# A change to a kernel

A Trainium2 kernel in raw Bass. Each change is traced through the code before it is run; then its result is given, and at the end why.

## The inputs

From the reference program:

~~~python
kernel_name = 'mk_adaln_d2_jaxref_r8_f9ac0c'
~~~

The reference program's inputs, by name, type and shape:

~~~text
L0_attn_J: float32 [4, 1024, 128]
L0_attn_W_Q: float32 [128, 128]
L0_attn_W_K: float32 [128, 128]
L0_attn_gamma: float32 [128]
L0_attn_beta: float32 [128]
L0_ffn_gate_w: float32 [8, 128]
L0_ffn_gate_b: float32 [8]
L0_ffn_w1: float32 [8, 128, 512]
L0_ffn_b1: float32 [8, 512]
L0_ffn_w2: float32 [8, 512, 128]
L0_ffn_b2: float32 [8, 128]
L0_c: float32 [4, 128]
L0_wmod: float32 [128, 768]
L1_attn_W_emb: float32 [2048, 128]
L1_attn_W_anchor: float32 [64, 64]
L1_attn_W_out: float32 [128, 1024]
L1_attn_b_out: float32 [128]
L1_ffn_w1_w: float32 [512, 128]
L1_ffn_w1_s: float32 [512]
L1_ffn_w2_w: float32 [512, 128]
L1_ffn_w2_s: float32 [512]
L1_ffn_h1_w: float32 [512, 512]
L1_ffn_h1_s: float32 [512]
L1_ffn_h2_w: float32 [512, 512]
L1_ffn_h2_s: float32 [512]
L1_ffn_w3_w: float32 [128, 512]
L1_ffn_w3_s: float32 [128]
L1_c: float32 [4, 128]
L1_wmod: float32 [128, 768]
~~~

## The kernel

This version passes the check below. Parts that the changes do not touch are left out, as marked.

~~~python
import itertools
from contextlib import ExitStack
import concourse.bass as bass
from concourse import mybir
ALU = mybir.AluOpType
ACT = mybir.ActivationFunctionType
F32 = mybir.dt.float32
F32R = mybir.dt.float32r
I32 = mybir.dt.int32
U32 = mybir.dt.uint32
X = mybir.AxisListType.X
B, N, D = 4, 1024, 128
T = N // 128
# ... lines 14 to 26 left out
NROW = 5
R_GG, R_GBETA, R_GB0, R_C1A1, R_SA1 = range(NROW)
# ... lines 29 to 33 left out
    def __init__(self, sem, jobs, by=1):
        self.sem, self.jobs, self.by = sem, list(jobs), by
# ... lines 36 to 49 left out
        self.sem, self.jobs = sem, list(jobs)
        self.at = {job: i for i, job in enumerate(self.jobs)}
        self.raised = 0
    def done(self, job):
        return self.sem, self.at[job] + 1
# ... lines 55 to 58 left out
def build(nc, ins, out):
    ctx = ExitStack()
    with ctx:
        def sb(name, shape, dt=F32):
            return ctx.enter_context(nc.sbuf_tensor(name, shape, dt))
        def sem(name):
            return ctx.enter_context(nc.semaphore(name))
        def f(ap):
            return ap.bitcast(F32)
        xa = sb("xa", [128, B, T, 128])
# ... lines 69 to 75 left out
        rows = sb("rows", [128, B, NROW, 128])
# ... lines 77 to 109 left out
        LNS = ("L0a", "L0i", "L0b", "L1a", "L1b")
# ... lines 111 to 113 left out
        nmr = {k: sb(f"nmr_{k}", [128, B, T]) for k in ("L0a", "L0b")}
# ... lines 115 to 150 left out
        w_oa = at("w_oa", 94, [128, H, 128])
        a_raw = at("a_raw", 0, [128, H * A])
        oh_f = at("oh_f", 48, [32, 1024])
        tri_f = at("tri_f", 52, [128, 128])
        ones_f = at("ones_f", 53, [128, 128])
        zeros = at("zeros", 54, [128, GT, 128])
        z = at("z", 56, [128, 2, T, 128])
        h0T = at("h0T", 64, [128, 2, G, GW])
        h0 = at("h0", 72, [128, T, 128])
        pm = at("pm", 76, [128, 2, 128])
        pcat = at("pcat", 77, [128, 2, 128])
        zb = at("zb", 80, [128, 2, T, 128])
        h1T = at("h1T", 88, [128, 2, G, GW])
        h1 = at("h1", 96, [128, 2, T, 128])
        wm = at("wm", 80, [128, 2, 768])
        mod = at("mod", 88, [128, 2, 6, 128])
        all_rows = at("all_rows", 96, [128, NROW, 128])
        work = at("work", 99, [128, 4, 128])
        gb_rows = at("gb_rows", 101, [128, 2, 128])
        wkq = at("wkq", 102, [128, 2, 128])
        first_rows = at("first_rows", 103, [128, 2, 128])
        wbuf = at("wbuf", 56, [128, 3, 2, 2, 512], F32R)
        xs = at("xs", 80, [128, 3, GT, 128])
        ysb = at("ysb", 86, [128, 2, GT, 128])
        yT = at("yT", 90, [128, 2, GW])
        ended = at("ended", 72, [128, NT, E])
        ended_at = at("ended_at", 79, [128, NT, E])
        mpick = at("mpick", 73, [128, NT, HC, E])
        mcnt = at("mcnt", 76, [128, E])
        mten = at("mten", 77, [128, 8, NT])
        mcmp = at("mcmp", 78, [128, E, E])
        moved = at("moved", 64, [128, B * TOP_K * T, E])
        movedf = at("movedf", 67, [128, B * TOP_K * T])
        hn = at("hn", 56, [128, T, 128])
        misc = at("misc", 60, [128, 2, GW])
        tmp = at("tmp", 64, [128, 2, GW])
        cmat = at("cmat", 68, [128, AC, 128])
        xb = at("xb", 72, [128, 2, T, 128])
        yb = at("yb", 80, [128, TOP_K, T, 128])
        ps = ctx.enter_context(nc.psum_tensor("ps", [128, 8, 512], F32))
        scratch = nc.dram_tensor("rows_by_batch", (B, NROW * 128), F32, kind="Internal").ap()
        wsplit = nc.dram_tensor("w_split", (E, 128, 2048), F32, kind="Internal").ap()
        disp = nc.dram_tensor("rows_by_expert", (DUMMY + GW, 128), F32, kind="Internal").ap()
        ydisp = nc.dram_tensor("y_by_expert", (NT * GW, 128), F32, kind="Internal").ap()
        gs2, ts, cs, bs, tiles_ = range(G), range(T), range(HC), range(B), range(NT)
        bgs = [(b, g) for b in bs for g in gs2]
        l_mod, l_mod1, l_ln, l_small, l_rows, l_rows1, l_scr, l_ffn, l_emb, l_dummy, l_pad = (sem(n) for n in
            ("mod_loaded", "mod1_loaded", "gamma_beta_loaded", "small_loaded", "rows_loaded", "rows1_loaded", "rows_written",
             "ffn_loaded", "emb_loaded", "dummy_written", "pads_written"))
        l_x = [sem(f"x_loaded{b}") for b in bs]
        l_w = [sem(f"w_loaded{q}") for q in range(4)]
        w_stored = [sem(f"w_stored{q}") for q in range(4)]
        scattered = [sem(f"scattered{b}") for b in bs]
        u_pool, u_silu = sem("consts_made"), sem("silu_made")
# ... lines 205 to 210 stand in the diff
        pe_zT, pe_h0 = Once(sem("pe_zT"), bgs), Once(sem("pe_h0"), bgs)
        pe_gram, pe_P = Once(sem("pe_gram"), bs), Once(sem("pe_P"), bs)
        pe_raw, pe_jn = Once(sem("pe_raw"), bgs), Once(sem("pe_jn"), bgs)
        pe_zbT, pe_h1 = Once(sem("pe_zbT"), bgs), Once(sem("pe_h1"), bgs)
        pe_gate, pe_rank, pe_cnt = Once(sem("pe_gate"), bs), Once(sem("pe_rank"), bs), sem("pe_cnt")
        act_z, act_zb = Once(sem("act_z"), bgs[1:]), Once(sem("act_zb"), bgs[1:])
        dve_z = Once(sem("dve_z"), ["z", "zb"])
        act_h0T, act_h0 = Once(sem("act_h0T"), bgs), Once(sem("act_h0"), bgs)
        act_h1T, act_h1 = Once(sem("act_h1T"), bgs), Once(sem("act_h1"), bgs)
        act_gs, act_th = Once(sem("act_gs"), bs), Once(sem("act_th"), bs)
        dve_var = {k: Once(sem(f"dve_var_{k}"), bs) for k in ("L0a", "L0i", "L0b")}
        dve_nmr = {k: Once(sem(f"dve_nmr_{k}"), bs) for k in ("L0a", "L0b")}
        POOL_ROOTS = {"L0a": 3, "L0i": 2, "L0b": 1}
        pool_rs = {k: Once(sem(f"pool_rs_{k}"), range(n)) for k, n in POOL_ROOTS.items()}
        dve_pm, dve_pcat = Once(sem("dve_pm"), bs), Once(sem("dve_pcat"), bs)
        dve_x1 = Once(sem("dve_x1"), bgs)
        dve_gt, dve_gap, dve_sel, dve_w = (Once(sem(n), bs) for n in ("dve_gt", "dve_gap", "dve_sel", "dve_w"))
        dve_rank, dve_pos = Once(sem("dve_rank"), bs), Once(sem("dve_pos"), bs)
        dve_tot, dve_meta, dve_ypos = Once(sem("dve_tot"), bs), sem("dve_meta"), sem("dve_ypos")
        jcs = [(j, c) for j in tiles_ for c in cs]
        m_w = [sem(f"m_w{s}") for s in range(3)]
        m_x = [sem(f"m_x{s}") for s in range(3)]
        y_stored = [sem(f"y_stored{s}") for s in range(2)]
        mp_x, mp_f, mp_s, mp_y = (Once(sem(n), o) for n, o in
                                  (("mp_x", tiles_), ("mp_f", jcs), ("mp_s", tiles_), ("mp_y", tiles_)))
        ma_hi, ma_gelu, ma_y = (Once(sem(n), o) for n, o in (("ma_hi", tiles_), ("ma_gelu", jcs), ("ma_y", tiles_)))
        md_lo, md_split, md_y = (Once(sem(n), o) for n, o in (("md_lo", tiles_), ("md_split", jcs), ("md_y", tiles_)))
        def loaded(sems, j):
            return sems[j % len(sems)], 16 * (j // len(sems) + 1)
        out_stored = [[sem(f"out_stored{i}{g}") for g in gs2] for i in range(2)]
        gathered = [sem(f"gathered{g}") for g in gs2]
        pe_res = Events(sem("pe_res"), [("A", 0), ("h3T", 0), ("A", 1), ("h3T", 1), ("F", 0), ("F", 1)])
        pe_h2T = Events(sem("pe_h2T"), gs2)
        pe_logits = Events(sem("pe_logits"), ts)
        pe_maxT = Events(sem("pe_maxT"), ts)
        pe_shift = Events(sem("pe_shift"), ts)
        pe_z = Events(sem("pe_z"), ts)
        pe_attnT = Events(sem("pe_attnT"), [(t, h) for t in ts for h in range(2)])
        pe_fin = Events(sem("pe_fin"), ["s"] + [("C", j) for j in range(4)] + [("O", g) for g in gs2])
        def ffn_jobs(g, part):
            if part == "ab":
                return [(g, k, c) for c in cs for k in "ab"]
            return [(g, part)] if part == "y" else [(g, part, c) for c in cs]
        ffn_order = [(0, "ab"), (0, "h1"), (1, "ab"), (0, "h2"), (1, "h1"), (0, "y"), (1, "h2"), (1, "y")]
        pe_ffn = Events(sem("pe_ffn"), [j for o in ffn_order for j in ffn_jobs(*o)])
        act_hi = Events(sem("act_hi"), [(g, c) for g in gs2 for c in cs])
        act_y0 = Events(sem("act_y0"), gs2)
        act_hT = Events(sem("act_hT"), gs2)
        act_maxT = Events(sem("act_maxT"), ts)
        act_exp = Events(sem("act_exp"), ts)
        act_attnT = Events(sem("act_attnT"), [(t, h) for t in ts for h in range(2)])
        act_zs = Events(sem("act_zs"), ["z"])
        act_y = Events(sem("act_y"), [("A", 0), ("A", 1), ("F", 0), ("F", 1)])
        act_h3T = Events(sem("act_h3T"), gs2)
# ... lines 265 to 298 left out
        def z_done(b, g):
            return act_z.done((b, g)) if b or g else dve_z.done("z")
# ... lines 301 to 310 left out
        def over_tiles(row, b, n):
            return rows[:, b, row, :].unsqueeze(1).broadcast_to([128, n, 128])
# ... lines 313 to 316 left out
        def _(sp):
# ... lines 318 to 323 left out
            load(xa[:, 0], by_tile(ins["x"][0]), l_x[0])
            load(wm[:, 1, :], ins["wmod"][:, 768:1536], l_mod1)
            load(gb_rows[0:B, 0, :], ins["gamma"].partition_broadcast(B), l_ln)
            load(gb_rows[0:B, 1, :], ins["beta"].partition_broadcast(B), l_ln)
# ... lines 328 to 331 left out
            for b in range(1, B):
                load(xa[:, b], by_tile(ins["x"][b]), l_x[b])
# ... lines 334 to 337 left out
            for i, s in enumerate((l_rows, l_rows1)):
# ... lines 339 to 404 left out
        @block.gpsimd
        def _(pool):
            gp = nc.gpsimd
            gp.memset(ident[:, :], 0.0).then_inc(u_pool, 1)
            gp.memset(ones[:, :], 1.0).then_inc(u_pool, 1)
            gp.memset(ones_f[:, :], 1.0).then_inc(u_pool, 1)
            gp.memset(neghalf[:, :], -0.5).then_inc(u_pool, 1)
            gp.memset(oh_f[:, :], 0.0).then_inc(u_pool, 1)
            pool.wait_ge(u_pool, 5)
            gp.affine_select(out=ident[:, :], in_=ident[:, :], compare_op=ALU.not_equal, fill=1.0, base=0,
                             pattern=[[-1, 128]], channel_multiplier=1).then_inc(u_pool, 1)
            gp.affine_select(out=tri_f[:, :], in_=ones_f[:, :], compare_op=ALU.is_gt, fill=0.0, base=0,
                             pattern=[[1, 128]], channel_multiplier=-1).then_inc(u_pool, 1)
            for base in (0, -H):
                v = oh_f[:, :].rearrange("p (h a) -> p h a", h=H)
                gp.affine_select(out=v, in_=v, compare_op=ALU.not_equal, fill=1.0, base=base,
                                 pattern=[[-1, H], [0, A]], channel_multiplier=1).then_inc(u_pool, 1)
                pool.wait_ge(u_pool, 8 if base == 0 else 9)
            gp.memset(zeros[:, :, :], 0.0).then_inc(u_pool, 1)
            def rstd(k, b):
                pool.wait_ge(*dve_var[k].done(b))
                gp.tensor_tensor(rs[k][:, b, :], ve[k][:, :], neghalf[:, :], ALU.pow)\
                    .then_inc(*pool_rs[k].raise_(b))
            def scatter(b, part):
                pool.wait_ge(*act_h1.done((b, 1)))
                pool.wait_ge(*dve_pos.done(b))
                for t in part:
                    for k in range(TOP_K):
                        gp.indirect_dma_start(disp, bass.IndirectOffsetOnAxis(pos[:, b, k, t:t + 1].bitcast(U32), 0),
                                              h1[:, b % 2, t, :], None).then_inc(scattered[b], 16)
            done = [0]
            def settled(ins_):
                done[0] += 1
                ins_.then_inc(pool_mod, 1)
                pool.wait_ge(pool_mod, done[0])
            def modulation(l):
                pool.wait_ge(*act_raw.done(l))
                mj = mod[0:B, l].rearrange("p (a j) d -> p j a d", a=2)
                w_ = work[0:B]
                settled(gp.tensor_scalar(mj[:, 1], mj[:, 1], 1.0, None, ALU.add))
                settled(gp.tensor_scalar(w_[:, 0:2, :], mj[:, 2], 0.0, 2.0, ALU.is_ge, ALU.mult))
                settled(gp.tensor_scalar(w_[:, 0:2, :], w_[:, 0:2, :], -1.0, None, ALU.add))
                settled(gp.tensor_tensor(w_[:, 2:4, :], w_[:, 0:2, :], mj[:, 2], ALU.mult))
                settled(gp.tensor_scalar(w_[:, 2:4, :], w_[:, 2:4, :], 0.25, None, ALU.max))
                settled(gp.tensor_tensor(mj[:, 2], w_[:, 0:2, :], w_[:, 2:4, :], ALU.mult))
            r_ = all_rows[0:B]
            rstd("L0a", 0)
            modulation(0)
            pool.wait_ge(l_ln, 32)
            settled(gp.tensor_tensor(r_[:, R_GG, :], mod[0:B, 0, 2, :], gb_rows[0:B, 0, :], ALU.mult))
            gp.tensor_tensor(r_[:, R_GBETA, :], mod[0:B, 0, 2, :], gb_rows[0:B, 1, :], ALU.mult)\
                .then_inc(*pool_rows.raise_(0))
            rstd("L0a", 1)
            modulation(1)
# ... lines 459 to 466 stand in the diff
                for t, k in places:
                    g = t // GT
                    if b and (t, k) == (g * GT, 0):
                        pool.wait_ge(*dve_comb.now(g, b - 1))
                    gp.indirect_dma_start(yb[:, k, t, :], None, ydisp,
                                          bass.IndirectOffsetOnAxis(ypos[:, b, k, t:t + 1].bitcast(U32), 0))\
                        .then_inc(gathered[g], 16)
            def rstd1(k, g, b):
                pool.wait_ge(*var[k].now(g, b))
                gp.tensor_tensor(rs[k][:, 0, g * GT:(g + 1) * GT], ve[k][:, g * GT:(g + 1) * GT], neghalf[:, 0:GT],
                                 ALU.pow).then_inc(*root[k].raise_(g))
            def modulate(g, b):
                pool.wait_ge(*norm["L1a"].now(g, b))
                h = hn[:, g * GT:(g + 1) * GT, :]
                gp.tensor_tensor(h, h, over_tiles(R_C1A1, b, GT), ALU.mult).then_inc(*pool_mul.raise_(g))
                pool.wait_ge(*pool_mul.now(g, b))
                gp.tensor_tensor(h, h, over_tiles(R_SA1, b, GT), ALU.add).then_inc(*pool_h.raise_(g))
            pool.wait_ge(dve_ypos, 1)
            pool.wait_ge(y_stored[0], 16 * ((NT + 1) // 2))
            pool.wait_ge(y_stored[1], 16 * (NT // 2))
            places = [(t, k) for t in ts for k in range(TOP_K)]
            gather(0, places)
            for g in gs2:
                rstd1("L1a", g, 0)
                modulate(g, 0)
            for b in bs:
                more = b + 1 < B
                pool.wait_ge(*dve_rec.now(0, b))
                asum = misc[:, :, :].rearrange("p a n -> p (a n)")
                gp.tensor_tensor(misc[:, :, :].rearrange("p k (h a) -> p (k h) a", a=A),
                                 ring[:, 0:2, :].rearrange("p k (h a) -> p (k h) a", a=A),
                                 lrec[:, :].unsqueeze(2).broadcast_to([128, H, A]), ALU.mult)\
                    .then_inc(*pool_attn0.raise_(0))
                if more:
                    gather(b + 1, places[0:2])
                for t in range(1, T):
                    pool.wait_ge(*dve_attn.now(t, b))
                    if t == 1:
                        pool.wait_ge(*pe_attnT.now((0, 1), b))
                    else:
                        pool.wait_ge(*pool_asum.now(t - 1, b))
                    gp.tensor_tensor(asum, asum, ring[:, 2 * (t % 2):2 * (t % 2) + 2, :]
                                     .rearrange("p a n -> p (a n)"), ALU.add).then_inc(*pool_asum.raise_(t))
                    if more and t < T - 2:
                        gather(b + 1, places[2 * t:2 * t + 2])
                if more:
                    gather(b + 1, places[2 * (T - 2):])
                if more:
                    for g in gs2:
                        rstd1("L1a", g, b + 1)
                for g in gs2:
                    rstd1("L1b", g, b)
                if more:
                    pool.wait_ge(*dve_split.now((1, "ab", HC - 1), b))
# ... lines 521 to 523 left out
        def _(act):
# ... lines 525 to 546 left out
            def z_made(b):
                if b >= 2:
                    act.wait_ge(*pe_zT.done((b - 2, 1)))
                normalize("L0a", xa[:, b], z[:, b % 2], b, act_z)
            def zb_made(b):
                if b >= 2:
                    act.wait_ge(*pe_zbT.done((b - 2, 1)))
                normalize("L0b", xa[:, b], zb[:, b % 2], b, act_zb)
# ... lines 555 to 566 left out
                if b:
                    act.wait_ge(*pe_P.done(b - 1))
                copy(gs[:, :], ps[:, 1, 0:128]).then_inc(*act_gs.raise_(b))
            def h1T_out(b, g):
                act.wait_ge(*pe_zbT.done((b, g)))
                if b >= 2:
                    act.wait_ge(*pe_gate.done(b - 2))
                    act.wait_ge(*pe_h1.done((b - 2, 1)))
                from_psum(7, h1T[:, b % 2, g, :], act_h1T, (b, g), ACT.Identity, scale=col(C1B0, b), bias=col(SB0, b))
            def h1_out(b, g):
                act.wait_ge(*pe_h1.done((b, g)))
                if b == 0:
                    act.wait_ge(l_scr, 2 * 16)
                if b >= 2:
                    act.wait_ge(scattered[b - 2], TOP_K * T * 16)
                from_psum(7, h1[:, b % 2, g * GT:(g + 1) * GT, :].rearrange("p t d -> p (t d)"), act_h1, (b, g))
            def tanh(b):
                act.wait_ge(*dve_gap.done(b))
                if b:
                    act.wait_ge(*dve_w.done(b - 1))
                sc.activation(th[:, :], gap[:, :], ACT.Tanh, scale=0.5).then_inc(*act_th.raise_(b))
            def raw_out(l):
                act.wait_ge(*pe_setup.done(f"raw{l}"))
                for j in range(2):
                    last = copy(mod[0:B, l, 3 * j:3 * j + 3, :].rearrange("p j d -> p (j d)"), ps[0:B, 2 + 2 * l + j, 0:384])
                last.then_inc(*act_raw.raise_(l))
            act.wait_ge(l_mod, 32)
            sc.activation(silu[:, :], silu[:, :], ACT.Silu).then_inc(u_silu, 1)
            act.wait_ge(u_pool, 5)
            load_table(ACT.Tanh)
            def first_half(b):
                for g in gs2:
                    h0T_out(b, g)
                for g in gs2:
                    h0_out(b, g)
                gram_out(b)
            raw_out(0)
            z_made(0)
            raw_out(1)
            act.wait_ge(*dve_setup.done("modt0"))
            first_half(0)
            z_made(1)
            first_half(1)
            act.wait_ge(*dve_setup.done("modt"))
            for b in bs:
                zb_made(b)
                for g in gs2:
                    h1T_out(b, g)
                if 0 < b < B - 2:
                    z_made(b + 2)
                for g in gs2:
                    h1_out(b, g)
                tanh(b)
                if b == 0:
# ... lines 621 to 627 stand in the diff
                copy(w[:, 0, :], ffn_raw[:, at_:at_ + n]).then_inc(*f_hi.raise_(i))
            def x_hi(j):
                act.wait_ge(*mp_x.done(j))
                if j >= 2:
                    act.wait_ge(*mp_f.done((j - 2, HC - 1)))
                from_psum(0, hT[:, j % 2, 0, :], ma_hi, j)
            def gelu(j, c):
                act.wait_ge(*mp_f.done((j, c)))
                if j:
                    act.wait_ge(*md_split.done((j - 1, c)))
                bias = b1sel[:, j, c:c + 1]
                if c in ACT_HI:
                    if j >= 2:
                        act.wait_ge(*mp_s.done(j - 2))
                    sc.activation(ring[:, c, :], ps[:, 2 + c, :], ACT.Gelu, bias=bias)
                    from_psum(2 + c, hid[:, j % 2, c, 0, :], ma_gelu, (j, c), ACT.Gelu, bias=bias)
                else:
                    from_psum(2 + c, ring[:, c, :], ma_gelu, (j, c), ACT.Gelu, bias=bias)
            def y_out(j):
                act.wait_ge(*mp_s.done(j))
                if j >= 2:
                    act.wait_ge(*mp_y.done(j - 2))
                from_psum(6 + j % 2, yT[:, j % 2, :], ma_y, j, ACT.Identity, bias=b2sel[:, j:j + 1], scale=1.0)
            load_table(ACT.Gelu)
            act.wait_ge(f_lo, 4)
            act.wait_ge(dve_meta, 1)
            x_hi(0)
            for j in range(NT + 2):
                if j >= 2:
                    y_out(j - 2)
                for c in cs:
                    if j < NT:
                        gelu(j, c)
                    if c == 2 and j + 1 < NT:
                        x_hi(j + 1)
            def gates_scaled(b, g):
                act.wait_ge(gathered[g], 16 * TOP_K * GT * (b + 1))
                for t in range(g * GT, (g + 1) * GT):
                    last = sc.activation(yb[:, 0, t, :], yb[:, 0, t, :], ACT.Copy, scale=wgt[:, b, 0, t:t + 1])
                last.then_inc(*act_y0.raise_(g))
            def hT_attn(b, g):
                act.wait_ge(*pe_h2T.now(g, b))
                act.wait_ge(*pe_logits.before(T - 1, b))
                from_psum(g, hTa[:, 0, g, :], act_hT, g)
            def attnT_out(t, b):
                if t == 0:
                    act.wait_ge(*pe_ffn.before((1, "y"), b))
                for h in range(2):
                    act.wait_ge(*pe_attnT.now((t, h), b))
                    copy(attnT[:, 4 * h:4 * h + 4, t * 128:(t + 1) * 128],
                         ps[:, h, :].rearrange("p (k n) -> p k n", k=4)).then_inc(*act_attnT.raise_((t, h)))
            def hidden(g, part, b, midway=None):
                dst = hset(sets[g, part])
                def rounded_product(c):
# ... lines 682 to 788 left out
                    load_table(ACT.Exp)
                    maxT_out(0, b + 1)
                out_y(1, b)
        @block.vector
        def _(dve):
            v = nc.vector
            flat = "p a n -> p (a n)"
            first, second = [sem("dve_chain_a"), 0], [sem("dve_chain_b"), 0]
            chains = {"setup": first, "rows": first, "experts": first, **{b: second for b in bs}}
            def settle(own, ins_):
                chain = chains[own]
                chain[1] += 1
                ins_.then_inc(chain[0], 1)
                dve.wait_ge(chain[0], chain[1])
            def settle_alone(own, ins_):
                settle(own, ins_)
                v.memset(pad[:, :], 0.0)
            def norm_stats(own, k, at_, srcs):
                n = len(srcs)
                for i, s in enumerate(srcs):
                    last = v.bn_stats(stats[:, i, :], s)
                settle_alone(own, last)
                for i in range(n):
                    last = v.bn_aggr(mv[k][:, at_ + i, :], stats[:, i, :])
                settle(own, last)
                return v.tensor_scalar(ve[k][:, at_:at_ + n], mv[k][:, at_:at_ + n, 1], EPS, None, ALU.add)
            def split(own, dst_hi, dst_lo, src, ev, job):
                settle(own, v.tensor_copy(dst_hi, src))
                v.tensor_tensor(dst_lo, src, f(dst_hi), ALU.subtract).then_inc(*ev.raise_(job))
            def over_e(ap):
                return ap.unsqueeze(2).broadcast_to([128, T, E])
            def over_t(ap):
                return ap.unsqueeze(1).broadcast_to([128, T, E])
            def over_j(ap, n=E):
                return ap.unsqueeze(1).broadcast_to([128, NT, n])
            def inverse_root(k, b):
                own, y, v_ = "rows", rs[k][:, b, :], ve[k][:, :]
                dve.wait_ge(*dve_var[k].done(b))
                settle(own, v.tensor_scalar(y.bitcast(I32), v_.bitcast(I32), -0.5, ROOT_BITS, ALU.mult, ALU.add))
                for _ in range(3):
                    settle(own, v.tensor_tensor(newton[:, 0, :], y, v_, ALU.mult))
                    settle(own, v.scalar_tensor_tensor(newton[:, 1, :], newton[:, 0, :], -0.5, y, ALU.mult, ALU.mult))
                    settle(own, v.scalar_tensor_tensor(y, newton[:, 1, :], 1.5, y, ALU.add, ALU.mult))
            def norm_ready(k, b):
                if b >= POOL_ROOTS[k]:
                    inverse_root(k, b)
                minus_mean(k, b)
            def half_normalized(k, dst, job):
                for t in range(GT):
                    last = v.tensor_scalar(dst[:, 0, t, :], xa[:, 0, t, :], mv[k][:, t, 0:1], rs[k][:, 0, t:t + 1],
                                           ALU.subtract, ALU.mult)
                last.then_inc(*dve_z.raise_(job))
            def beta(b):
                dve.wait_ge(*act_z.done((b, 1)))
# ... lines 843 to 850 stand in the diff
                norm_stats("rows", "L0a", 0, [xa[:, b, t, :] for t in ts]).then_inc(*dve_var["L0a"].raise_(b))
            def minus_mean(k, b):
                if b < POOL_ROOTS[k]:
                    dve.wait_ge(*pool_rs[k].done(b))
                v.scalar_tensor_tensor(nmr[k][:, b, :], mv[k][:, :, 0], -1.0, rs[k][:, b, :], ALU.mult, ALU.mult)\
                    .then_inc(*dve_nmr[k].raise_(b))
            def centred(b):
                own = "rows"
                dve.wait_ge(*pe_P.done(b))
                if b >= 2:
                    dve.wait_ge(*pe_jn.done((b - 2, 1)))
                v.scalar_tensor_tensor(pm[:, b % 2, :], ps[:, 1, 128:256], D ** -0.5, ident[:, :], ALU.mult, ALU.add)\
                    .then_inc(*dve_pm.raise_(b))
                dve.wait_ge(*dve_pm.done(b))
                settle(own, v.tensor_reduce(pmean[:, :], pm[:, b % 2, :], X, ALU.add))
                settle(own, v.tensor_scalar(pmean[:, :], pmean[:, :], -1.0 / D, None, ALU.mult))
                v.scalar_tensor_tensor(pcat[:, b % 2, :], pm[:, b % 2, :], pmean[:, :],
                                       rows[:, b, R_GG, :] if b else first_rows[:, 0, :], ALU.add, ALU.mult)\
                    .then_inc(*dve_pcat.raise_(b))
            def jn(t, bank):
                return ps[:, bank + t // GT, (t % GT) * 128:(t % GT + 1) * 128]
            def inner_stats(b):
                for g in gs2:
# ... lines 874 to 879 stand in the diff
                    dve.wait_ge(*pe_jn.done((b, g)))
                    for t in range(g * GT, (g + 1) * GT):
                        last = v.scalar_tensor_tensor(xa[:, b, t, :], jn(t, 4), rs["L0i"][:, b, t:t + 1], xa[:, b, t, :],
                                                      ALU.mult, ALU.add)
                    last.then_inc(*dve_x1.raise_((b, g)))
                dve.wait_ge(*dve_x1.done((b, 1)))
            def second_stats(b):
                v.memset(pad[:, :], 0.0)
                norm_stats("rows", "L0b", 0, [xa[:, b, t, :] for t in ts]).then_inc(*dve_var["L0b"].raise_(b))
            def choose(b):
                own = "rows"
                dve.wait_ge(*pe_gate.done(b))
                v.tensor_tensor(gt[:, :, :], ps[:, 6, GATES].rearrange("p (t e) -> p t e", t=T), over_t(gateb[:, :]),
                                ALU.add).then_inc(*dve_gt.raise_(b))
                dve.wait_ge(*dve_gt.done(b))
                settle(own, v.tensor_reduce(best[:, 0, :], gt[:, :, :], X, ALU.max))
                for k, src in enumerate((gt, g2)):
                    settle(own, v.tensor_tensor(eq[:, :, :], src[:, :, :], over_e(best[:, 2 * k, :]), ALU.is_equal))
                    settle(own, v.tensor_tensor(eq[:, :, :], eq[:, :, :], over_t(order[:, :]), ALU.mult))
                    settle(own, v.tensor_reduce(best[:, 2 * k + 1, :], eq[:, :, :], X, ALU.max))
                    settle(own, v.tensor_tensor(chosen[:, b, k], eq[:, :, :], over_e(best[:, 2 * k + 1, :]), ALU.is_equal))
                    if k == 0:
                        settle(own, v.scalar_tensor_tensor(g2[:, :, :], chosen[:, b, 0], TAKEN, gt[:, :, :], ALU.mult, ALU.add))
                        settle(own, v.tensor_reduce(best[:, 2, :], g2[:, :, :], X, ALU.max))
                        if b:
                            dve.wait_ge(*act_th.done(b - 1))
                        v.tensor_tensor(gap[:, :], best[:, 0, :], best[:, 2, :], ALU.subtract).then_inc(*dve_gap.raise_(b))
                v.tensor_tensor(sel[:, :, :], chosen[:, b, 0], chosen[:, b, 1], ALU.add).then_inc(*dve_sel.raise_(b))
                dve.wait_ge(*dve_sel.done(b))
            def totals(b):
                settle("rows", v.tensor_reduce(tsum[:, :], f(sel[:, :, :]).rearrange("p t e -> p e t"), X, ALU.add))
                dve.wait_ge(*pe_rank.done(b))
                v.tensor_tensor(tot[:, :], f(tot[:, :]), tsum[:, :], ALU.add).then_inc(*dve_tot.raise_(b))
            def weights(b):
                dve.wait_ge(*act_th.done(b))
                v.tensor_scalar(wgt[:, b, 0, :], th[:, :], 0.5, 0.5, ALU.mult, ALU.add)
                v.tensor_scalar(wgt[:, b, 1, :], th[:, :], -0.5, 0.5, ALU.mult, ALU.add).then_inc(*dve_w.raise_(b))
            def positions(b):
                own = "rows"
                dve.wait_ge(*pe_rank.done(b))
                v.tensor_tensor(rank[:, :, :], ps[:, 6, RANKS].rearrange("p (t e) -> p t e", t=T), over_t(erow[:, :]),
                                ALU.add).then_inc(*dve_rank.raise_(b))
                dve.wait_ge(*dve_rank.done(b))
                settle(own, v.tensor_tensor(place[:, :, :, :], chosen[:, b],
                                            rank[:, :, :].unsqueeze(1).broadcast_to([128, TOP_K, T, E]), ALU.mult))
                settle(own, v.tensor_reduce(posf[:, b], place[:, :, :, :], X, ALU.add))
                v.tensor_copy(pos[:, b], posf[:, b]).then_inc(*dve_pos.raise_(b))
            def plan_tiles():
                own = "rows"
                dve.wait_ge(pe_cnt, 1)
                settle(own, v.tensor_copy(mcnt[:, :], ps[:, 6, COUNTS]))
                v.tensor_tensor(padrow[:, :], mcnt[:, :], erow[:, :], ALU.add)
                settle(own, v.tensor_tensor(mcmp[:, :, :], mcnt[:, :].unsqueeze(2).broadcast_to([128, E, E]),
                                            thr[:, :].unsqueeze(1).broadcast_to([128, E, E]), ALU.is_gt))
                settle(own, v.tensor_reduce(mten[:, 0, 0:E], mcmp[:, :, :], X, ALU.add))
                settle(own, v.tensor_tensor(mcmp[:, :, :], mten[:, 0, 0:E].unsqueeze(1).broadcast_to([128, E, E]),
                                            upto[:, :, :], ALU.mult))
                settle(own, v.tensor_reduce(mten[:, 1, 0:E], mcmp[:, :, :], X, ALU.add))
# ... lines 938 to 940 left out
                v.tensor_reduce(mten[:, 2, :], ended[:, :, :], X, ALU.add)
# ... lines 942 to 945 left out
                settle(own, v.scalar_tensor_tensor(mten[:, 6, :], mten[:, 5, :], float(GW), mten[:, 4, :],
                                                   ALU.mult, ALU.add))
# ... lines 948 to 955 left out
                                            .broadcast_to([128, NT, HC, E]), ALU.mult))
                v.tensor_reduce(b1sel[:, :, :], mpick[:, :, :, :], X, ALU.add)
                settle(own, v.tensor_tensor(ended_at[:, :, :], ended[:, :, :], over_j(b2[:, :]), ALU.mult))
                v.tensor_reduce(b2sel[:, :], ended_at[:, :, :], X, ALU.add).then_inc(dve_meta, 1)
            def y_positions():
                own = "rows"
                first_tile, n = mten[:, 1, 0:E], B * TOP_K * T
                settle(own, v.tensor_tensor(mcnt[:, :], first_tile, mten[:, 0, 0:E], ALU.subtract))
                settle(own, v.scalar_tensor_tensor(mcnt[:, :], mcnt[:, :], float(GW), erow[:, :], ALU.mult, ALU.subtract))
                settle(own, v.tensor_tensor(moved[:, :, :], chosen[:, :, :, :, :].rearrange("p b k t e -> p (b k t) e"),
                                            mcnt[:, :].unsqueeze(1).broadcast_to([128, n, E]), ALU.mult))
                settle(own, v.tensor_reduce(movedf[:, :], moved[:, :, :], X, ALU.add))
                settle(own, v.tensor_tensor(movedf[:, :], movedf[:, :], posf[:, :, :, :].rearrange("p b k t -> p (b k t)"),
                                            ALU.add))
                v.tensor_copy(ypos[:, :, :, :].rearrange("p b k t -> p (b k t)"), movedf[:, :]).then_inc(dve_ypos, 1)
            def remainders(q, i):
                dve.wait_ge(*w_hi.done(q))
                v.tensor_tensor(parts[q % 2][:, :, i, 1, :], raw[q % 2][:, i], f(parts[q % 2][:, :, i, 0, :]),
                                ALU.subtract).then_inc(w_lo[q], 1)
            first_stats(0)
            dve.wait_ge(*pe_setup.done("cols0"))
            pt = ps[:, 1, 0:2 * B].rearrange("p (j b) -> p b j", b=B)
            v.tensor_scalar(modt[:, :, C1A0], pt[:, :, 0], 1.0, None, ALU.add)
            v.tensor_copy(modt[:, :, SA0], pt[:, :, 1]).then_inc(*dve_setup.raise_("modt0"))
            norm_ready("L0a", 0)
            half_normalized("L0a", z, "z")
            dve.wait_ge(*pe_setup.done("ww"))
            v.tensor_copy(wwt[:, :], ps[:, 6, 0:128]).then_inc(*dve_setup.raise_("wwt"))
            dve.wait_ge(u_pool, 9)
            v.tensor_copy(ltri[:, :], tri_f[:, :])
            v.tensor_copy(ones_r[:, :], ones_f[:, :]).then_inc(*dve_setup.raise_("consts"))
            first_stats(1)
            dve.wait_ge(*pe_setup.done("rows"))
            v.tensor_copy(first_rows[:, :, :].rearrange("p r d -> p (r d)"), ps[:, 6, 0:256])\
                .then_inc(*dve_setup.raise_("rows"))
            dve.wait_ge(*dve_setup.done("rows"))
            centred(0)
            norm_ready("L0a", 1)
            beta(0)
            inner_stats(0)
            dve.wait_ge(l_small, 8 * 16)
            dve.wait_ge(*pe_setup.done("cols"))
            pt = ps[:, 6, 0:6 * B].rearrange("p (j b) -> p b j", b=B)
            v.tensor_copy(modt[:, :, C1B0:GA1 + 1], pt[:, :, 0:3])
            v.tensor_scalar(modt[:, :, GABO], pt[:, :, 2], bout[:, :], None, ALU.mult)
            v.tensor_copy(modt[:, :, C1B1:SB1 + 1], pt[:, :, 3:5])
            v.tensor_scalar(modt[:, :, GBS3], pt[:, :, 5], fs[:, 4 * HC:4 * HC + 1], None, ALU.mult).then_inc(*dve_setup.raise_("modt"))
            settle("setup", v.tensor_copy(jv[:, :], ps[:, 6, 128:160]))
            residual_1(0)
            second_stats(0)
            v.tensor_scalar(order[:, :], jv[:, 0:E], -1.0, float(E), ALU.mult, ALU.add)
            v.tensor_scalar(erow[:, :], jv[:, 0:E], float(REGION), None, ALU.mult)
            v.tensor_scalar(thr[:, :], jv[:, 0:E], float(GW), None, ALU.mult)
            v.tensor_scalar(tot[:, :], jv[:, 0:E], 0.0, None, ALU.mult)
# ... lines 1010 to 1022 stand in the diff
            for b in bs:
                if b:
                    totals(b - 1)
                    weights(b - 1)
                if b == 1:
# ... lines 1028 to 1037 stand in the diff
                    residual_1(b + 1)
                choose(b)
# ... lines 1040 to 1053 stand in the diff
                w, at_, n = L1_PARTS[i]
                dve.wait_ge(*f_hi.done(i))
                v.tensor_tensor(w[:, 1, :], ffn_raw[:, at_:at_ + n], f(w[:, 0, :]), ALU.subtract).then_inc(f_lo, 1)
            def x_lo(j):
                dve.wait_ge(*ma_hi.done(j))
                v.tensor_tensor(hT[:, j % 2, 1, :], ps[:, 0, :], f(hT[:, j % 2, 0, :]), ALU.subtract)\
                    .then_inc(*md_lo.raise_(j))
            def split_expert(j, c):
                dve.wait_ge(*ma_gelu.done((j, c)))
                if j >= 2 and c == 0:
                    dve.wait_ge(*mp_s.done(j - 2))
                hi, lo = hid[:, j % 2, c, 0, :], hid[:, j % 2, c, 1, :]
                if c in ACT_HI:
                    v.tensor_tensor(lo, ring[:, c, :], f(hi), ALU.subtract).then_inc(*md_split.raise_((j, c)))
                else:
                    split("experts", hi, lo, ring[:, c, :], md_split, (j, c))
            def y_rows(j):
                dve.wait_ge(*mp_y.done(j))
                if j >= 2:
                    dve.wait_ge(*loaded(y_stored, j - 2))
                v.tensor_copy(ysb[:, j % 2].rearrange("p t d -> p (t d)"), ps[:, 1, :]).then_inc(*md_y.raise_(j))
            x_lo(0)
            for j in range(NT + 2):
                for c in cs:
                    if j < NT:
                        split_expert(j, c)
                    if c == 2 and j + 1 < NT:
                        x_lo(j + 1)
                    if c == 2 and j >= 2:
                        y_rows(j - 2)
            def combine(b, g):
                own, t_ = b, slice(g * GT, (g + 1) * GT)
                dve.wait_ge(*act_y0.now(g, b))
                for t in range(g * GT, (g + 1) * GT):
                    last = v.scalar_tensor_tensor(yb[:, 0, t, :], yb[:, 1, t, :], wgt[:, b, 1, t:t + 1], yb[:, 0, t, :],
                                                  ALU.mult, ALU.add)
                settle(own, last)
                settle(own, v.tensor_tensor(yb[:, 0, t_, :], yb[:, 0, t_, :], over_tiles(R_GB0, b, GT), ALU.mult))
                if b >= 2:
                    dve.wait_ge(out_stored[b % 2][g], 16 * (b // 2))
                v.tensor_tensor(xb[:, b % 2, t_, :], yb[:, 0, t_, :], xa[:, b, t_, :], ALU.add)\
                    .then_inc(*dve_comb.raise_(g))
                dve.wait_ge(*dve_comb.now(g, b))
                stats_of("L1a", g, b)
            def stats_of(k, g, b):
                v.memset(pad[:, :], 0.0)
                norm_stats(b, k, g * GT, [xb[:, b % 2, t, :] for t in range(g * GT, (g + 1) * GT)])\
                    .then_inc(*var[k].raise_(g))
            def normalized(k, g, b):
                dve.wait_ge(*root[k].now(g, b))
                for i in range(GT):
                    t = g * GT + i
                    dst = hn[:, t, :] if k == "L1a" else misc[:, g, i * 128:(i + 1) * 128]
                    last = v.tensor_scalar(dst, xb[:, b % 2, t, :], mv[k][:, t, 0:1], rs[k][:, 0, t:t + 1],
                                           ALU.subtract, ALU.mult)
                last.then_inc(*norm[k].raise_(g))
            def residual(p, g, bank, b):
                x_ = xb[:, b % 2, g * GT:(g + 1) * GT, :]
                dve.wait_ge(*pe_res.now((p, g), b))
                v.tensor_tensor(x_, x_, ps[:, bank, :].rearrange("p (t d) -> p t d", t=GT), ALU.add)\
# ... lines 1114 to 1140 left out
            def sums(t, b):
# ... lines 1142 to 1144 left out
                settle(b, v.tensor_reduce(lsum[:, :], exponentials(t), X, ALU.add))
# ... lines 1146 to 1151 left out
            def hidden(g, part, b, midway=None):
# ... lines 1153 to 1162 left out
                for c in cs:
                    dve.wait_ge(*act_ffn.now((g, part, c), b))
                    if part == "ab":
# ... lines 1166 to 1168 left out
                        elif g:
# ... lines 1170 to 1193 left out
            settle("rows", v.tensor_reduce(flag[:, :], ps[0:1, 0, 0:128], X, ALU.max))
            settle("rows", v.tensor_scalar(flag[:, :], flag[:, :], 0.0, None, ALU.is_gt))
# ... lines 1196 to 1264 left out
        def _(pe):
# ... lines 1266 to 1280 left out
            def z_transposed(b, g):
# ... lines 1282 to 1284 left out
                elif b:
# ... lines 1286 to 1315 left out
            def jn_raw(b):
                pe.wait_ge(*dve_pm.done(b))
                if b:
                    pe.wait_ge(*dve_var["L0i"].done(b - 1))
# ... lines 1320 to 1660 left out
def kernel(**inputs):
# ... lines 1662 to 1673 left out
    arrays = {
        "x": c(i["L0_attn_J"]),
        "W_Q": c(i["L0_attn_W_Q"]), "W_K": c(i["L0_attn_W_K"]),
        "gamma": c(i["L0_attn_gamma"]), "beta": c(i["L0_attn_beta"]),
# ... lines 1678 to 1699 left out
~~~

## The check

Each version is built for the chip and then run in the instruction-level simulator with its race detector on. The run must end, and the outputs must be finite and agree with the reference within bounds. A version can fail by a data race, a semaphore race, a deadlock, NaN or inf, wrong values, a read of memory that it has not written, or a refusal by the build. The simulator fills memory that was never written with NaN and refuses most reads of bytes that still belong to an earlier tile.

## Change 1, to the kernel above

~~~diff
--- before.py
+++ after.py
@@ -205,6 +205,7 @@
         pe_setup = Once(sem("pe_setup"), ["cols0", "raw0", "raw1", "ww", "rows", "cols"])
         dve_setup = Once(sem("dve_setup"), ["modt0", "wwt", "consts", "rows", "modt", "jv"])
         act_raw, pool_rows, pool_mod = Once(sem("act_raw"), range(2)), Once(sem("pool_rows"), range(2)), sem("pool_mod")
+        pool_beta = sem("pool_beta")
         w_hi, w_lo = Once(sem("w_hi"), range(4)), [sem(f"w_lo{q}") for q in range(4)]
         f_hi, f_lo = Once(sem("f_hi"), range(4)), sem("f_lo")
         u_emb, u_anch, u_anch_hi, u_vout = (sem(n) for n in ("emb_made", "anch_made", "anch_hi", "vout_made"))
@@ -459,8 +460,13 @@
             settled(gp.tensor_copy(r_[:, R_GB0, :], mod[0:B, 0, 5, :]))
             settled(gp.tensor_copy(r_[:, R_C1A1, :], mod[0:B, 1, 1, :]))
             gp.tensor_copy(r_[:, R_SA1, :], mod[0:B, 1, 0, :]).then_inc(*pool_rows.raise_(1))
-            for k, b in (("L0i", 0), ("L0b", 0), ("L0i", 1), ("L0a", 2)):
-                rstd(k, b)
+            rstd("L0i", 0)
+            rstd("L0b", 0)
+            pool.wait_ge(l_rows, 16)
+            pool.wait_ge(*act_z.done((1, 1)))
+            gp.tensor_tensor(xa[:, 1], xa[:, 1], over_tiles(R_GBETA, 1, T), ALU.add).then_inc(pool_beta, 1)
+            rstd("L0a", 2)
+            rstd("L0i", 1)
             for b in bs:
                 scatter(b, ts)
             def gather(b, places):
@@ -621,7 +627,7 @@
                     z_made(b + 2)
                 if b + 2 < B:
                     first_half(b + 2)
-                for q in ((0,), (1,), (2, 3), ())[b]:
+                for q in ((0,), (1,), (2,), (3,))[b]:
                     expert_hi(q)
             act.wait_ge(l_ffn, 16)
             for i, (w, at_, n) in enumerate(L1_PARTS):
@@ -843,8 +849,6 @@
                 if b == 0:
                     dve.wait_ge(*dve_z.done("z"))
                 row = over_tiles(R_GBETA, b, T) if b else first_rows[:, 1, :].unsqueeze(1).broadcast_to([128, T, 128])
-                if b == 1:
-                    dve.wait_ge(l_rows, 16)
                 settle("rows", v.tensor_tensor(xa[:, b], xa[:, b], row, ALU.add))
             def first_stats(b):
                 dve.wait_ge(l_x[b], 16)
@@ -874,6 +878,8 @@
                     dve.wait_ge(*pe_raw.done((b, g)))
                 norm_stats("rows", "L0i", 0, [jn(t, 2) for t in ts]).then_inc(*dve_var["L0i"].raise_(b))
             def residual_1(b):
+                if b == 1:
+                    dve.wait_ge(pool_beta, 1)
                 if b < POOL_ROOTS["L0i"]:
                     dve.wait_ge(*pool_rs["L0i"].done(b))
                 for g in gs2:
@@ -1010,13 +1016,12 @@
             v.tensor_tensor(upto[:, :, :], jv[:, 0:E].unsqueeze(1).broadcast_to([128, E, E]),
                             jv[:, 0:E].unsqueeze(2).broadcast_to([128, E, E]), ALU.is_le).then_inc(*dve_setup.raise_("jv"))
             dve.wait_ge(*dve_setup.done("jv"))
-            beta(1)
             norm_ready("L0b", 0)
             half_normalized("L0b", zb, "zb")
             centred(1)
-            inner_stats(1)
             v.tensor_copy(onehot[:, :], oh_f[:, :])
             first_stats(2)
+            inner_stats(1)
             def both(q):
                 for i in range(2):
                     remainders(q, i)
@@ -1028,10 +1033,11 @@
                     first_stats(3)
                     norm_ready("L0a", 3)
                 if b == B - 1:
+                    both(1)
                     both(2)
-                    both(3)
                 if b and b + 1 < B:
                     centred(b + 1)
+                    dve.wait_ge(l_rows, 16)
                     beta(b + 1)
                     inner_stats(b + 1)
                     inverse_root("L0i", b + 1)
@@ -1040,14 +1046,15 @@
                 if b == 0:
                     norm_ready("L0a", 2)
                     residual_1(1)
-                elif b + 1 < B:
-                    both(b - 1)
+                elif b == 1:
+                    both(0)
                 positions(b)
                 if b + 1 < B:
                     second_stats(b + 1)
                     norm_ready("L0b", b + 1)
             totals(B - 1)
             weights(B - 1)
+            both(3)
             plan_tiles()
             y_positions()
             for i in range(4):
~~~

### Trace

1. The diff, hunk by hunk.
- Hunk 1 adds the semaphore `pool_beta`.
- Hunk 2 (Pool) splits the root loop. The order was L0i0, L0b0, L0i1, L0a2. It becomes L0i0, L0b0, waits on `l_rows` and `act_z (1,1)`, an add into `xa[:, 1]` of `rows[:, 1, R_GBETA]`, L0a2, L0i1.
- Hunk 3 (ACT) moves expert 3 from trip b=2 to trip b=3.
- Hunk 4 removes `if b == 1: dve.wait_ge(l_rows, 16)` from `beta`.
- Hunk 5 makes `residual_1(1)` wait for `pool_beta` to reach 1.
- Hunk 6 (DVE) drops `beta(1)` and moves `inner_stats(1)` behind `first_stats(2)`.
- Hunk 7 changes the experts handled at b=3 to `both(1)` and `both(2)`, and adds `dve.wait_ge(l_rows, 16)` between `centred(b + 1)` and `beta(b + 1)`.
- Hunk 8 runs `both(0)` at b=1, nothing at b=2, and `both(3)` after `weights(B - 1)`.

2. The Pool add: operands. `xa[:, 1]` is [128, T, 128] fp32 in SBUF. `over_tiles(R_GBETA, 1, T)` broadcasts `rows[:, 1, 1, :]` to the same shape. No operand is in PSUM, so the Trainium skill's rule in the GPSIMD reference that this engine has no PSUM access is respected. `modulate` already uses the same form on Pool. The operands are legal.

3. Is the Pool add ordered against the earlier readers of `xa[:, 1]`? They are `first_stats(1)` on DVE and `z_made(1)` on ACT. `pool.wait_ge(*act_z.done((1, 1)))` covers ACT's normalisation. That normalisation uses `nmr["L0a"]` of batch 1, raised by `minus_mean` after the settled `bn_aggr` of batch 1. The body of `normalize` is left out, but `dve_nmr` has no other evident reader. The load itself is covered through `l_x[1]` in `first_stats`. The old `beta(1)` rested on the same `act_z` wait.
Later accesses: `residual_1(1)` reads and writes `xa[:, 1]` behind `dve.wait_ge(pool_beta, 1)`, and the increment sits on the add itself. `second_stats(1)` and `zb_made(1)` follow `residual_1(1)`. So `xa` is closed.

4. Do the exchanged root orders deadlock? On DVE, `first_stats(2)` raises `dve_var["L0a"]` for 2, then `inner_stats(1)` raises `dve_var["L0i"]` for 1. Pool now takes L0a2, then L0i1, which is the same order. The add needs `act_z (1,1)`. ACT reaches `z_made(1)` after `first_half(0)`, which depends on none of the new Pool work. In trip b=0, `norm_ready("L0a", 2)` waits for a root that follows the add, and `residual_1(1)` waits for `pool_beta` and root L0i1. Every producer lies ahead of its waiter, so there is no cycle here.

5. Are `ve`, `mv` and `stats` reused safely? `ve["L0a"]` is rewritten by `first_stats(2)` after `norm_ready("L0a", 1)` waited for Pool's read of batch 1. `ve["L0i"]` is rewritten by `inner_stats(1)` after `residual_1(0)` waited for root L0i0. `stats` is shared, but each `norm_stats` settles its `bn_aggr` before it returns the last instruction. These close.

6. Experts. `parts[q % 2]` and `raw[q % 2]` have two slots. DVE runs `both(0)` at b=1, `both(1)` and `both(2)` at b=3 before `choose(3)`, and `both(3)` after `weights(3)`. ACT runs q=0,1,2,3 at b=0,1,2,3, each after `tanh(b)`.
- q=2 reuses slot 0, and needs the remainders of 0, done at DVE trip 1 after `choose(1)`.
- At DVE trip 3, `both(2)` waits on `w_hi` for 2, raised at ACT trip 2 after `tanh(2)`, which needs only `choose(2)`. That is satisfied.
- q=3 reuses slot 1 after `both(1)`. ACT reaches it after `tanh(3)`, which needs `choose(3)`, and that comes after `both(1)`. DVE meanwhile needs `act_th` of 3, raised before `expert_hi(3)`. Then `both(3)` follows.
The body of `expert_hi` and SP's loads are left out; the printed lines show no cycle.

7. The removed wait. The removed line stood in `beta(1)`, and DVE is in order, so that wait also covered DVE's later reads of those rows of `rows` that `l_rows` counts. Who reads `rows` on DVE after the old place? `beta(1)` was followed by `norm_ready("L0b", 0)`, `half_normalized` and then `centred(1)`. `centred` reads `rows[:, b, R_GG, :] if b else first_rows[:, 0, :]`. For b=1 that is `rows[:, 1, 0, :]`, written by the DMA that `l_rows` counts. Batch 0 reads `first_rows`, which DVE copied from PSUM, so `centred(0)` never needed the load.
Where does DVE now first wait for `l_rows`? The new line stands in the `if b and b + 1 < B` branch, after `centred(b + 1)`. Its first trip is b=1, after `centred(2)`. Hence both `centred(1)` and `centred(2)` come ahead of that explicit wait.

8. Does another wait carry the order to `centred(1)`? Pool does wait on `l_rows`, but DVE first learns of Pool's progress past that point through `pool_beta` or through `pool_rs` L0a2 and L0i1. All of those are waited for in trip b=0, after `centred(1)`. The roots awaited before it are L0a0, L0a1, L0i0 and L0b0, all issued by Pool ahead of its `l_rows` wait.
The remaining waits before the read are `dve_setup` "jv", `dve_z`, `pe_P.done(1)`, `dve_pm`, and earlier `l_small`, `l_x` and `pe_setup`. `pe_P(1)` rests on `gram_out(1)` in ACT's `first_half(1)`. ACT's only visible link to the rows is `act.wait_ge(l_scr, 2 * 16)` in `h1_out(0)`. That comes later in ACT's queue and counts writes to DRAM scratch, not the load into `rows`. PE's lines for P are left out, but nothing printed gives PE an operand from `rows`.
The DMA page of the Trainium skill says the only ordering a kernel author has for a transfer is its completion semaphore at the full count. `l_small` is another semaphore and says nothing of this load.

9. `centred(2)` is different. By trip b=1 DVE has passed `residual_1(1)`, whose `pool_beta` wait implies Pool saw `l_rows` at 16. So only `centred(1)` is exposed. Its read of `rows[:, 1, R_GG, :]` and the row-load DMA's write have no order between them.

10. Weighing. The Pool add, the exchanged roots and the shifted expert splits close on the printed lines. The dropped `l_rows` wait leaves `centred(1)` on DVE unordered with the load of `rows`. If the load lands late, the read would see unwritten bytes, but the missing order holds whatever the timing. The forecast is a data race on `rows`, between the row load and the `pcat` instruction of batch 1.

Verdict before the run: it fails with a data race (chance of passing: 5 in 100).

### Result

The version failed with a data race.

~~~text
RaceCondition: Single-core race (core 0)
READ(rows) without proper synchronization with prior op WRITE(rows) that updates rows_loaded to 16, but this READ only waited on rows_loaded >= 0. The prior op is SDMA packets on HWDGE queue of SP (qSPDynamicHW) engines 0,1,2,3,4,5,6,7,8,9,10,11,12,13,14,15 (#20 on engine 0).
Prior Instruction I-165 :  SP DMACopy wait:S[rows_written]>=16 out=[dt.float32@rows_set:[[2560, 128], [640, 4], [1, 256]]] in=[dt.float32@rows_by_batch_set:[[0, 128], [640, 4], [1, 256]]] queue=qSPDynamicHW mode=Copy oob_is_err=True cce_op=AluOpType.bypass single_packet=False ant_dge_precooked=True  update:S[rows_loaded]+=16
Current Instruction I-3145 : DVE TensorScalarPtr wait:S[dve_chain_a]>=14 out=[dt.float32@pcat_71_set+128:[[256, 128], [1, 128]]] in=[dt.float32@pm_70_set+128:[[256, 128], [1, 128]], dt.float32@pmean_set:[[1, 128], [1, 1]], dt.float32@rows_set+640:[[2560, 128], [1, 128]]] op0=AluOpType.add reverse0=False op1=AluOpType.mult reverse1=False apply_transpose=False is_tensor_scalar_addr=False is_scalar_tensor_tensor=True is_tensor_tensor_scan=False negate_second_output=False  update:S[dve_pcat]++1
~~~

## Trying a fix

Step 7 found it: I-3145 is the `pcat` instruction of `centred(1)`, `rows_set+640` is `rows[:, 1, R_GG, :]`, and `rows_loaded >= 0` means no wait on `l_rows` reached it. DVE needs that wait before `centred(1)`; the new line in the batch loop stands too late.

~~~diff
--- before.py
+++ after.py
@@ -1019,4 +1019,5 @@
             norm_ready("L0b", 0)
             half_normalized("L0b", zb, "zb")
+            dve.wait_ge(l_rows, 16)
             centred(1)
             v.tensor_copy(onehot[:, :], oh_f[:, :])
~~~

The full count of 16 now precedes DVE's first read of the loaded `rows`, and every later DVE read of those two rows follows in queue order. The old wait stood earlier in the same queue, before `norm_ready("L0b", 0)`, so a new deadlock is unlikely. The remaining risk is a fault that this race hid, chiefly in the moved `both(3)` or the left-out `expert_hi` and SP loads. The Pool add and the root order close on printed lines. Chance of passing: 87 in 100.

The patched version passed the check.

The run confirms that one wait on `l_rows` ahead of `centred(1)` removes the reported race without a deadlock in the simulator; the patched version was not run on a chip. The patch cures the fault and keeps the whole change. It holds back the statements of `centred(1)` that do not read `rows`; directly before the `pcat` instruction would also do. The wait before `beta(b + 1)` is now redundant.

## Why change 1 failed

The deciding rule is that data loaded by a DMA may be read only by an engine ordered behind that DMA's completion, here the full count of its completion semaphore. It comes from the Trainium skill's DMA page, which gives that semaphore as the only order for landed data. Before the change, the wait in `beta(1)` gave it to DVE. A chip is exposed too: a late load would leave stale bytes in the operand. How often that occurs is not run.

The trace in hindsight. The cause was reached. Step 7 found the removed wait, and step 8 decided the case by excluding Pool as a carrier; recounted, both hold in that. Two steps say too much or too little, without harm to the conclusion. Step 6 says that `tanh(2)` needs only `choose(2)`, but `tanh` also waits on `dve_w.done(b - 1)`; `weights(1)` stands ahead of `choose(2)` on DVE, so no cycle arises. Step 8's list of the remaining waits leaves out `u_pool`, `act_z` of (0, 1), and `pe_P`, `pe_raw`, `pe_jn` and `dve_x1` of batch 0; no printed line ties any of them to `l_rows`. Steps 3, 6 and 8 touch left-out bodies (`normalize`, `expert_hi`, PE's lines for P) and say so or hedge. The pass of the patched version is consistent with steps 3 to 6 closing, in the simulator only.

To carry over. When a semaphore wait leaves its place in an engine's queue, as when the block that holds it moves to another engine, list the later accesses on the old engine that lived under that wait by program order, and check that each is still ordered behind what was awaited, by a wait on that semaphore or by another wait or an explicit drain that carries the order.
